# A change to a kernel

A Trainium2 kernel in raw Bass. Each change is traced through the code before it is run; then its result is given, and at the end why.

## The inputs

From the reference program:

~~~python
kernel_name = 'mk_gnn_preln_d2_gnn_r8_703ef8'
~~~

The reference program's inputs, by name, type and shape:

~~~text
x: float32 [6250, 256]
src: int32 [106250]
dst: int32 [106250]
edge_weight: float32 [106250]
L0_gnn_ln6_g: float32 [256]
L0_gnn_ln6_b: float32 [256]
L0_gnn_W6: float32 [256, 256]
L0_gnn_b6: float32 [256]
L0_gnn_ln7_g: float32 [256]
L0_gnn_ln7_b: float32 [256]
L0_gnn_W7: float32 [256, 256]
L0_gnn_b7: float32 [256]
L0_gnn_Wp: float32 [256, 256]
L0_gnn_bp: float32 [256]
L1_gnn_gat_W: float32 [256, 256]
L1_gnn_att_src: float32 [4, 64]
L1_gnn_att_dst: float32 [4, 64]
L1_gnn_gat_bias: float32 [256]
L1_gnn_prelu1_a: float32 [256]
L1_gnn_Wq: float32 [256, 256]
L1_gnn_bq: float32 [256]
L1_gnn_Wk: float32 [256, 256]
L1_gnn_bk: float32 [256]
L1_gnn_Wv: float32 [256, 256]
L1_gnn_bv: float32 [256]
L1_gnn_Wskip: float32 [256, 256]
L1_gnn_bskip: float32 [256]
L1_gnn_prelu2_a: float32 [256]
~~~

## The kernel

This version passes the check below. Parts that the changes do not touch are left out, as marked.

~~~python
from contextlib import ExitStack
import concourse.bass as bass
from concourse import mybir
F32 = mybir.dt.float32
I32 = mybir.dt.int32
I16 = mybir.dt.int16
ALU = mybir.AluOpType
ACT = mybir.ActivationFunctionType
P = 128
N = 6250
E = 106250
D = 256
H = 4
HC = D // H
U = 8
GE = U * P
NG = -(-E // GE)
NC = NG * U
NT = -(-N // P)
NP = NT * P
# ... lines 21 to 23 left out
AGW = 264
UW = 16
GW = UW * P
NGW = NC // UW
NBW = 4
QW = 4
NLOOP = 8
# ... lines 31 to 34 left out
NCH = -(-NC // P)
TABLE_BITS = (1 << 14) - 1
TABLE_FITS = "the table is worked out from the group's own destinations"
WINDOW_FITS = "a group's windows end less than P nodes after the next group's first node"
class Shared:
    pass
class Tally:
    def __init__(self, eng, sem):
        self.eng, self.sem, self.base, self.k = eng, sem, 0, 0
    def at(self, base):
        self.base, self.k = base, 0
    def chain(self, ins):
        self.k += 1
        ins.then_inc(self.sem, 1)
        self.eng.wait_ge(self.sem, self.base + self.k)
        return ins
def load_pack(nc, m, eng, g):
    both = eng.value_load(m.ctw[0:1, bass.ds(g * TW + TW - 1, 1)]) & TABLE_BITS
    bounded = lambda v, lo, hi: nc.s_assert_within(v, lo, hi, skip_runtime_bounds_check_because=TABLE_FITS)
    return bounded(both & 63, 1, NT), bounded(both >> 6, 0, NT)
# ... lines 55 to 64 left out
def hold(m, eng):
    eng.sem_inc(m.held[str(eng.engine)], 1)
def window_start(nc, d0, i):
    return nc.s_assert_within(d0 + i * P, 0, NP - 1, skip_runtime_bounds_check_because=WINDOW_FITS)
def load_wide(nc, m, eng, g, keys):
    lim = {"d0": (0, 0, N - 1), "nwin": (1, 1, NT), "base": (2, 0, NGW + NT), "last": (3, 0, N - 1), "xb": (4, 0, NT)}
    return [nc.s_assert_within(eng.value_load(m.ctw[0:1, bass.ds(g * TW + k, 1)]) & TABLE_BITS, lo, hi,
                               skip_runtime_bounds_check_because=TABLE_FITS)
            for k, lo, hi in (lim[n] for n in keys)]
def prepare(nc, m, a):
# ... lines 75 to 77 left out
    B = P // A
    LB = 7
    NLB = NT // LB
    HG = NGW // 2
    assert NTB * TB == NGW and NLB * LB == NT and HG * 2 == NGW
    with ExitStack() as c:
        sb = lambda n, s, d=F32: c.enter_context(nc.sbuf_tensor("in_" + n, s, d))
        sem = semaphores(nc, c, "in_")
        pt = c.enter_context(nc.psum_tensor("in_ps", [P, 4, 512], F32))
        psW = c.enter_context(nc.psum_tensor("in_psW", [TB * A, 2, 512], F32))
        psX, psD = (c.enter_context(nc.psum_tensor("in_" + n, [P, 512], F32)) for n in ("psX", "psD"))
        dstR, loF, hiF = sb("dstR", [P, NC], I32), sb("loF", [P, NC]), sb("hiF", [P, NC])
        lo, hi = sb("lo", [P, 2, UW, TB, B]), sb("hi", [P, 2, UW, TB, A])
        sums, part, acc = sb("sums", [TB * A, NTB, TB, B]), sb("part", [1, HG * P]), sb("acc", [1, NW])
        h = sb("h", [P, NT, D])
# ... lines 93 to 95 left out
        degT, posT, disT = (sb(n, [NT, P]) for n in ("degT", "posT", "disT"))
        dis = sb("dis", [P, NT])
# ... lines 98 to 109 left out
        gw, zrow = sb("gw", [P, 2, D]), sb("zrow", [P, 2, AGW])
# ... lines 111 to 115 left out
        (s_set, s_ld, s_ew, s_seg, s_w, s_v, s_d0, s_rel, s_rel2, s_lo, s_hi, s_mm, s_sums, s_wst, s_tab, s_xo, s_xm, s_acc,
# ... lines 117 to 121 left out
        block = c.enter_context(nc.Block())
        rows = lambda t_: t_[0:NP, :].rearrange("(t p) n -> p t n", p=P)
        batch = lambda j: slice(j * LB, j * LB + LB)
        WLOADS = ((m.w6, "W6T"), (m.w7, "W7T"), (m.wp, "WpT"), (gw, "gat_W"), (gwT, "gat_WT"), (att, "att"),
                  (wqT, "WqT"), (wkb, "WkTb"), (m.wv, "Wv"), (m.wsk, "Wskip"))
        NWL = len(WLOADS) + 2 + len(m.ROWS) + 1
        ON_ACT = (0, 2, 4, 6)
        @block.gpsimd
        def _(pool):
            y = Tally(pool, s_hd)
            nc.gpsimd.iota(m.iota[:], [[1, P]], base=0, channel_multiplier=0, allow_small_or_imprecise_dtypes=True)
            nc.gpsimd.iota(m.iotap[:], [[1, 1]], base=0, channel_multiplier=1, allow_small_or_imprecise_dtypes=True)
# ... lines 134 to 147 left out
                    to = acc[0:1, bass.ds(d0, P)]
                    y.chain(nc.gpsimd.tensor_tensor(to, to, part[0:1, (g % HG) * P:(g % HG) * P + P], ALU.add))
        @block.sync
        def _(sp):
            sp.dma_start(dstR[:], a["dst_cols"]).then_inc(s_ld, 16)
            with nc.allow_non_contiguous_dma(reason="first destination of each group"):
                sp.dma_start(d0w[0:1, 0:NGW], a["ends"][0:1, :, 0]).then_inc(s_ld, 16)
# ... lines 155 to 162 stand in the diff
            with nc.allow_non_contiguous_dma(reason="a column of biases"):
                sp.dma_start(bqc[:], a["bq"].rearrange("(k p) -> p k", p=P)).then_inc(s_w, 16)
            sp.dma_start(m.bsk[:], a["bskip"].rearrange("(a n) -> a n", a=1)).then_inc(s_w, 16)
            sp.wait_ge(s_sums, 2)
            with nc.allow_non_contiguous_dma(reason="the blocks of a group's own rows and columns"):
                for gi in range(TB):
                    sp.dma_start(m.wsum.rearrange("(t g a b) -> g a t b", g=TB, a=A, b=B)[gi],
# ... lines 170 to 173 left out
            for t_, n in ((m.t3, AGW), (m.xa, D), (m.sk, D), (m.t2, D), (m.x1, RW), (m.t4, RW), (m.qk, RW)):
# ... lines 175 to 185 left out
            sp.dma_start(places[:, 0:NC // P, :], rr[:, 0:NC // P, :]).then_inc(s_st, 16)
            sp.dma_start(places[0:NC % P, NC // P, :], rr[0:NC % P, NC // P, :]).then_inc(s_st, 16)
            for j in range(NLB):
                if j in ON_ACT:
                    sp.wait_ge(s_sca, ON_ACT.index(j) + 1)
                else:
                    sp.wait_ge(s_scd, j - (j + 1) // 2 + 1)
                sp.dma_start(rows(m.t1)[:, batch(j), :], h[:, batch(j), :]).then_inc(s_st, 16)
# ... lines 194 to 197 left out
        def _(dve):
# ... lines 199 to 203 left out
            nc.vector.memset(m.relW[:, NC:NC + UW], -1.0)
            nc.vector.memset(m.wF[:, NC:NC + UW], 0.0)
# ... lines 206 to 208 left out
            y.chain(nc.vector.tensor_tensor(grp(m.relW[:, 0:NC]), grp(loF[:]),
                                            pt[:, 3, 0:NGW].unsqueeze(2).broadcast_to([P, NGW, UW]), ALU.subtract))
            y.chain(nc.vector.tensor_copy(dstR[:], m.relW[:, 0:NC]))
            y.chain(nc.vector.tensor_scalar(dstR[:], dstR[:], 4, None, ALU.arith_shift_right))
            y.chain(nc.vector.tensor_copy(hiF[:], dstR[:]))
            y.chain(nc.vector.scalar_tensor_tensor(loF[:], hiF[:], -float(B), m.relW[:, 0:NC], ALU.mult, ALU.add))
            dve.wait_ge(s_set, 1)
            for t in range(NTB):
                each = lambda t_, n: t_[:, t * TB * UW:(t + 1) * TB * UW].rearrange("p (g u) -> p u g", u=UW).unsqueeze(3).broadcast_to([P, UW, TB, n])
                upto = lambda n: m.iota[:, 0:n].unsqueeze(1).unsqueeze(1).broadcast_to([P, UW, TB, n])
# ... lines 219 to 224 left out
                nc.vector.tensor_tensor(hi[:, t % 2], hi[:, t % 2], each(m.wF[:, 0:NC], A), ALU.mult).then_inc(s_hi, 1)
# ... lines 226 to 248 left out
            nc.vector.tensor_scalar(m.steps[:], m.iota[:, 0:NT], float(P), None, ALU.mult)
            nc.vector.memset(m.rcolW[:, NGW:NGW + 1], 0.0)
            y.chain(nc.vector.tensor_scalar(m.first[:], m.iota[:, 0:NT], 0.0, None, ALU.is_equal))
# ... lines 252 to 257 left out
            with dve.If(total > 0):
                with dve.Fori(0, NGW) as g:
                    d0, nwin, xb = load_wide(nc, m, dve, g, ("d0", "nwin", "xb"))
                    hold(m, dve)
                    with dve.If(nwin > 1):
                        with dve.Fori(1, nwin) as i:
                            e1 = xb + i
                            nc.vector.tensor_copy(wx[:], m.wF[:, bass.ds(g * UW, UW)])
# ... lines 266 to 269 left out
                            for u in range(UW):
                                last = nc.vector.tensor_scalar(ohx[:, u * P:u * P + P], m.iota[:], relz[:, u:u + 1], None, ALU.is_equal)
# ... lines 272 to 295 left out
            def affine(j):
                dve.wait_ge(s_nrm2, j + 1)
                y.chain(nc.vector.tensor_tensor(h[:, batch(j), :], h[:, batch(j), :],
                                                m.row("g6").unsqueeze(1).broadcast_to([P, LB, D]), ALU.mult))
                nc.vector.tensor_tensor(h[:, batch(j), :], h[:, batch(j), :],
                                        m.row("c6").unsqueeze(1).broadcast_to([P, LB, D]), ALU.add).then_inc(s_gc, 1)
            dve.wait_ge(s_w, 16 * NWL)
# ... lines 303 to 324 left out
            nc.vector.tensor_copy(dis[:], psD[:, 0:NT]).then_inc(s_dd, 1)
            dve.wait_ge(s_dd, 1)
            dve.wait_ge(s_gc, NLB)
            for j in range(NLB):
                if j not in ON_ACT:
                    nc.vector.tensor_tensor(h[:, batch(j), :], h[:, batch(j), :],
                                            dis[:, batch(j)].unsqueeze(2).broadcast_to([P, LB, D]), ALU.mult).then_inc(s_scd, 1)
            dve.wait_ge(s_ew, 32)
            rel, lastE = grp(m.relW[:, 0:NC]), grp(m.lastE[:])
# ... lines 334 to 366 left out
        def _(pe):
# ... lines 368 to 404 left out
            pe.wait_ge(s_w, 16 * NWL)
# ... lines 406 to 412 left out
            nc.tensor.transpose(psD[:, 0:NT], disT[:], m.ident[0:NT, 0:NT]).then_inc(s_dT, 1)
# ... lines 414 to 423 left out
        def _(act):
            for j in range(NLB):
                act.dma_start(h[:, batch(j), :], rows(a["x"])[:, batch(j), :]).then_inc(s_x[j], 16)
# ... lines 427 to 439 left out
            def first_half(j):
                normalise(j, 0, ACT.Relu, s_nm1, s_nrm1)
                act.wait_ge(s_nrm1, j + 1)
                act.dma_start(rows(m.h0)[:, batch(j), 0:D], h[:, batch(j), :]).then_inc(s_h0[j], 16)
# ... lines 444 to 463 left out
            with nc.allow_non_contiguous_dma(reason="a column of the records"):
                act.dma_start(rows(m.h0)[:, :, D], dis[:]).then_inc(s_col, 16)
# ... lines 466 to 471 left out
def gcn_layer(nc, m, tag, layer):
# ... lines 473 to 475 left out
    LD = 32 if layer == 1 else 48
    ST = 32
    KN = 9 if layer == 1 else 5
    with ExitStack() as c:
        sb = lambda n, s, d=F32: c.enter_context(nc.sbuf_tensor(tag + n, s, d))
        sem = semaphores(nc, c, tag)
        psb = lambda n: c.enter_context(nc.psum_tensor(tag + n, [P, 512], F32))
        G = sb("G", [P, NBW, UW, D])
        oh, scol = sb("oh", [P, UW, P]), sb("scol", [P, 1])
# ... lines 485 to 492 left out
        ps, psT, psO, psP, psG = (psb(n) for n in ("ps", "psT", "psO", "psP", "psG"))
        s_g = [[sem(f"gath{b}{q}") for q in range(UW // QW)] for b in range(NBW)]
# ... lines 495 to 500 left out
        def _(pool):
            nc.gpsimd.memset(stage[:], 0.0).then_inc(s_zero, 1)
            for g in range(NGW):
                b = g % NBW
                if g >= NBW:
                    pool.wait_ge(s_done, g - NBW + 1)
                for u in range(UW):
                    pool.indirect_dma_start(G[:, b, u, :], None, table, IOA(ap=m.srcI[:, g * UW + u:g * UW + u + 1],
                                                                            axis=0)).then_inc(s_g[b][u // QW], 16)
        @block.sync
        def _(sp):
# ... lines 512 to 535 left out
            with sp.Fori(0, NGW) as k:
                d0, last = load_wide(nc, m, sp, k, ("d0", "last"))
                nwin, past = load_pack(nc, m, sp, k)
# ... lines 539 to 548 left out
        def _(dve):
            y = Tally(dve, s_chain)
            def spread(k, w, q):
                dve.wait_ge(s_ohu, w * UW + (q + 1) * QW)
                hold(m, dve)
                for u in range(q * QW, q * QW + QW):
                    nc.vector.tensor_scalar(oh[:, u, :], m.iota[:], relx[:, u:u + 1], wx[:, u:u + 1],
                                            ALU.is_equal, ALU.mult).then_inc(s_oh, 1)
            def node(n, between):
# ... lines 558 to 561 left out
                if layer == 2:
                    nc.vector.tensor_tensor(xb[:], xin[:], m.row("bp"), ALU.add)
# ... lines 564 to 581 left out
                if layer == 1:
# ... lines 583 to 587 left out
                    y.chain(nc.vector.tensor_tensor(nb[:], nb[:], m.row("g7"), ALU.mult))
                    nc.vector.scalar_tensor_tensor(o2[:], m.row("c7"), dis, nb[:], ALU.mult, ALU.add).then_inc(s_res, 1)
# ... lines 590 to 596 left out
            with dve.Fori(0, NGW) as k:
                nwin, past = load_pack(nc, m, dve, k)
                base = past + k
                with dve.Fori(0, nwin) as i:
                    w = base + i
                    y.at(w * KN)
                    y.chain(nc.vector.tensor_copy(wx[:], m.wF[:, bass.ds(k * UW, UW)]))
# ... lines 604 to 607 left out
                    def between():
                        nc.vector.tensor_tensor(scol[:], m.rcolW[:, bass.ds(k, 1)], m.first[:, bass.ds(i, 1)],
# ... lines 610 to 617 left out
        def _(pe):
# ... lines 619 to 628 left out
            def step(n, j):
# ... lines 630 to 633 left out
                if layer == 2:
                    if j == 2:
                        turn(n, o1, s_hid, s_turn2)
                    if j == 3:
                        multiply(n, 1, psP, m.wp, D, s_lt2, s_prod2)
                    if j == 4:
                        turn(n, nb, s_nrm, s_turn3)
                    if j == 5:
                        multiply(n, 2, psG, m.gw, AGW, s_lt3, s_prod3)
# ... lines 643 to 645 left out
            with pe.Fori(0, NGW // NBW) as t:
                for b in range(NBW):
                    nwin, past = load_pack(nc, m, pe, t * NBW + b)
                    base = past + (t * NBW + b)
                    with pe.Fori(0, nwin) as i:
                        w = base + i
                        for u in range(UW):
# ... lines 653 to 657 left out
                            if u == UW - 1:
                                pe.wait_ge(s_scol, w + 1)
                                nc.tensor.matmul(ps[0:1, 0:D], scol[:], stage[:], start=False, stop=False)
                            if u % QW == 0:
                                pe.wait_ge(s_g[b][u // QW], t * (16 * QW) + 16 * QW)
                                pe.wait_ge(s_oh, w * UW + u + QW)
                            last = nc.tensor.matmul(ps[:, 0:D], oh[:, u, :], G[:, b, u, :], start=(u == 0), stop=(u == UW - 1))
                            if u % QW == QW - 1 and u < UW - 1:
                                last.then_inc(s_ohu, QW)
                        last.then_inc(s_ohu, QW)
# ... lines 668 to 673 left out
        def _(act):
# ... lines 675 to 687 left out
            def result(n):
# ... lines 689 to 692 left out
                nc.scalar.activation(t3[:], psG[:, 0:AGW], ACT.Copy, scale=rd[:, 0:1]).then_inc(s_res, 1)
            act.wait_ge(s_zero, 1)
            act.sem_inc(s_ev, 1)
            with act.Fori(0, NGW) as k:
                nwin, past = load_pack(nc, m, act, k)
                base = past + k
                with act.Fori(0, nwin) as i:
# ... lines 700 to 703 left out
                    nc.scalar.activation(stage[:], ps[:, 0:D], ACT.Copy).then_inc(s_ev, 1)
# ... lines 705 to 711 left out
def gat_layer(nc, m):
    tag = "g3_"
    LD, ST, NQ = 16, 48, UW // QW
    GL = UW * 16
    SW = HC + 1
    with ExitStack() as c:
        sb = lambda n, s, d=F32: c.enter_context(nc.sbuf_tensor(tag + n, s, d))
# ... lines 719 to 725 stand in the diff
        L, F, W, M, W2 = (sb(n, [P, H, UW]) for n in ("L", "F", "W", "M", "W2"))
        T, z, mkx = sb("T", [P, 2, H, UW]), sb("z", [P, H, UW + 1]), sb("mkx", [P, 2, H, UW])
        run, In, Lb, Out = sb("run", [H, P + 1]), sb("In", [H, P]), sb("Lb", [H, P + 1]), sb("Out", [H, P])
        pf, rec, e = sb("pf", [1, H]), sb("rec", [P, AGW]), sb("e", [P, 2, H])
        v, v2, t4, lt, q_ = sb("v", [P, D]), sb("v2", [P, D]), sb("t4r", [P, RW]), sb("lt", [P, 2, P]), sb("q", [P, RW])
        skip = sb("skip", [P, D])
        mx, ls, m2, ab, sm, rs = (sb(n, [P, H]) for n in ("mx", "ls", "m2", "ab", "sm", "rs"))
        psA, psP, ps, psN, psO, psR = (psb("psA", [P, 512]), psb("psP", [P, 512]), psb("ps", [P, 512]), psb("psN", [P, 512]),
# ... lines 734 to 738 left out
        s_g = [sem(f"gath{b}") for b in range(NBW)]
# ... lines 740 to 742 left out
        (s_zero, s_relx, s_oh, s_hT, s_pa, s_aq, s_pw, s_agx, s_ev, s_scol, s_pf, s_mkx, s_L, s_F, s_s1, s_rt, s_run, s_Lb, s_In,
         s_s2, s_cpy, s_bt, s_edge, s_W2, s_M, s_z, s_exp, s_lastM, s_gp, s_xch, s_xoh, s_xpa, s_xpu, s_xwin, s_own,
         s_node, s_ex, s_exn, s_e, s_used, s_red, s_x1, s_turn, s_lt, s_prod, s_res, s_st) = (sem(n) for n in (
             "zero", "relx", "oh", "hT", "pa", "aq", "pw", "agx", "ev", "scol", "pf", "mkx", "L", "F", "s1", "rt", "run", "Lb", "In",
             "s2", "cpy", "bt", "edge", "W2", "M", "z", "exp", "lastM", "gp", "xch", "xoh", "xpa", "xpu", "xwin", "own",
             "node", "ex", "exn", "e", "used", "red", "x1", "turn", "lt", "prod", "res", "st"))
        block = c.enter_context(nc.Block())
        heads = lambda t_: t_.rearrange("p u (h c) -> p u h c", h=H)
        uh = lambda t_: t_.rearrange("p h u -> p u h")
        flat = lambda t_: t_.rearrange("p h u -> p (h u)")
# ... lines 753 to 765 stand in the diff
                return True, True, True
            return k < NGW, k >= 1, k + 1 < NGW
        @block.gpsimd
        def _(pool):
            nc.gpsimd.memset(run[:], -BIG)
            nc.gpsimd.memset(Lb[:], -BIG)
            nc.gpsimd.memset(t4[:], 1.0)
            nc.gpsimd.memset(stage[:], 0.0).then_inc(s_zero, 1)
            for g in range(NGW):
                b = g % NBW
                if g >= NBW:
                    pool.wait_ge(s_gp, (g - NBW + 1) * NQ)
# ... lines 778 to 781 left out
        def _(sp):
# ... lines 783 to 796 left out
            def places(k, b):
                sp.dma_start(relb[:, b % 2, :], m.relrow[bass.ds(k * (UW * P), UW * P)].partition_broadcast(P)).then_inc(s_rb[b % 2], 16)
            def window(k, r):
                d0, = load_wide(nc, m, sp, k, ("d0",))
                sp.dma_start(win[:, r, :], m.t3[bass.ds(d0, P), ROW:AGW]).then_inc(s_win[r], 16)
            def row_masks(k, r):
                sp.dma_start(mkr[:, r, :], m.rmask[bass.ds(k * (3 * (P + 1)), 3 * (P + 1))].partition_broadcast(H)).then_inc(s_mk[r], 16)
            def body(k, kq, kh, b, past):
                logits, agg, lead = parts(k)
                if lead:
                    if agg:
                        sp.wait_ge(s_s2, k)
                        hold(m, sp)
                    row_masks(k + 1, (b + 1) % 2)
                if not isinstance(k, int) or k + 2 < NGW:
                    sp.wait_ge(s_pa, k + 1)
                    hold(m, sp)
                    window(k + 2, b % 2)
                if logits:
                    d0, = load_wide(nc, m, sp, k, ("d0",))
                    nwin, xb = load_pack(nc, m, sp, k)
                    with sp.If(nwin > 1):
                        with sp.Fori(1, nwin) as i:
                            sp.wait_ge(s_xpa, xb + i)
                            hold(m, sp)
                            sp.dma_start(winx[:], m.t3[bass.ds(window_start(nc, d0, i), P), ROW:AGW]).then_inc(s_xwin, 16)
                if not isinstance(k, int) or k + 2 < NGW:
                    sp.wait_ge(s_s1, k + 1)
                    hold(m, sp)
                    places(k + 2, b)
                if agg:
                    d0, last = load_wide(nc, m, sp, k - 1, ("d0", "last"))
                    nwin, xb = load_pack(nc, m, sp, k - 1)
                    base = xb + (k - 1)
                    turn(base, d0, last)
                    with sp.If(nwin > 1):
                        with sp.Fori(1, nwin) as i:
                            turn(base + i, window_start(nc, d0, i), window_start(nc, d0, i - 1))
# ... lines 835 to 840 left out
            load(0)
            passes(sp, body)
            base, last = load_wide(nc, m, sp, NGW, ("base", "last"))
            store(base, last)
            sp.wait_ge(s_st, (base + 2) * ST)
            hold(m, sp)
        @block.vector
# ... lines 848 to 858 stand in the diff
                hold(m, dve)
                nc.vector.tensor_scalar(ohT[:, q * QW:q * QW + QW, :].rearrange("p u e -> p (u e)"),
                                        relb[:, b % 2, q * QW * P:(q + 1) * QW * P], m.iotap[:, 0:1], None,
                                        ALU.is_equal).then_inc(s_hT, 1)
            def extra_turned(b, i, fill):
                nc.vector.tensor_scalar(ohT[:].rearrange("p u e -> p (u e)"), relb[:, b % 2, :], m.steps[:, bass.ds(i, 1)],
                                        m.iotap[:, 0:1], ALU.subtract, ALU.is_equal).then_inc(s_xoh, 1)
                dve.wait_ge(s_xoh, fill + 1)
                hold(m, dve)
            def extra_hot(k, i, fill, ch):
                nc.vector.tensor_scalar(relz[:], cols(m.relW, k), m.steps[:, bass.ds(i, 1)], None, ALU.subtract).then_inc(s_xch, 1)
                dve.wait_ge(s_xch, ch + 1)
                for u in range(UW):
                    last = nc.vector.tensor_scalar(ohT[:, u, :], m.iota[:], relz[:, u:u + 1], None, ALU.is_equal)
# ... lines 873 to 876 left out
            def node_maxima(n):
# ... lines 878 to 883 left out
                nc.vector.tensor_tensor(ls[:], mine[:, :, HC], rec[:, ROW:AGW], ALU.add).then_inc(s_node, 1)
# ... lines 885 to 887 left out
                y.chain(nc.vector.tensor_tensor(mx[:], mx[:], stage[:, ROW:AGW], ALU.add))
# ... lines 889 to 891 left out
            def node_factors(n):
# ... lines 893 to 899 left out
                nc.vector.tensor_tensor(e[:], e[:], rs[:].unsqueeze(1).broadcast_to([P, 2, H]), ALU.mult).then_inc(s_e, 1)
            def node_rows(n):
# ... lines 902 to 912 left out
                y.chain(nc.vector.tensor_tensor(v[:], v[:], m.row("gat_bias"), ALU.add))
            def node_prelu(n):
                dve.wait_ge(s_st, n * ST + ST)
                hold(m, dve)
                nc.vector.scalar_tensor_tensor(t4[:, 0:D], v[:], 0.0, m.row("prelu1"), ALU.min, ALU.mult).then_inc(s_x1, 1)
# ... lines 918 to 925 left out
            def logits_more(k, b, nwin, xb, xb1):
                hold(m, dve)
                with dve.If(nwin > 1):
                    with dve.Fori(1, nwin) as i:
# ... lines 930 to 938 left out
            def aggregate_more(k, nwin, xb, filled, scored):
                hold(m, dve)
                with dve.If(nwin > 1):
                    with dve.Fori(1, nwin) as i:
# ... lines 943 to 948 left out
            def weigh(b, q):
                us = slice(q * QW, q * QW + QW)
                part = lambda t_: heads(t_[:, :, 0:ROW])[:, us, :, 0:HC]
                nc.vector.tensor_tensor(part(Gp[:, b % 2]), part(G[:, b]), uh(p)[:, us].unsqueeze(3).broadcast_to([P, QW, H, HC]),
                                        ALU.mult).then_inc(s_gp, 1)
            def body(k, kq, kh, b, past):
# ... lines 955 to 958 left out
                if agg:
                    nwin1, xb1 = past or load_pack(nc, m, dve, k - 1)
# ... lines 961 to 971 left out
                if lead:
                    dve.wait_ge(s_oh, k * NQ + NQ)
# ... lines 974 to 986 left out
                if lead:
# ... lines 988 to 990 left out
                    for q in range(NQ):
# ... lines 992 to 1016 left out
                if lead:
                    dve.wait_ge(s_relx, k + 2)
                    for q in range(NQ):
                        one_hot(k + 1, b + 1, q)
                if logits:
# ... lines 1022 to 1024 left out
                    nc.vector.tensor_tensor(T[:], edge.unsqueeze(2).broadcast_to([P, 2, H, UW]),
                                            psB.unsqueeze(3).broadcast_to([P, 2, H, UW]), ALU.add).then_inc(s_edge, 1)
# ... lines 1027 to 1043 left out
                if logits:
                    if not (isinstance(k, int) and k < 2):
                        dve.wait_ge(s_aq, (k - 1) * NQ)
# ... lines 1047 to 1049 left out
                    nc.vector.tensor_tensor(Gp[:, r, :, ROW:AGW], uh(M[:]),
                                            cols(m.lastE, k).unsqueeze(2).broadcast_to([P, UW, H]), ALU.mult).then_inc(s_lastM, 1)
                    dve.wait_ge(s_exp, k + 1)
                    hold(m, dve)
                    for q in range(NQ):
# ... lines 1055 to 1060 left out
            for q in range(NQ):
                turned_hot(0, 16, q)
            for q in range(NQ):
                one_hot(0, 0, q)
            passes(dve, body)
# ... lines 1066 to 1068 left out
        def _(pe):
            def score(k, kh, b, q):
                if q == 0:
                    pe.wait_ge(s_win[b % 2], kh * 16 + 16)
                pe.wait_ge(s_hT, k * NQ + q + 1)
                hold(m, pe)
                for u in range(q * QW, q * QW + QW):
                    last = nc.tensor.matmul(psA[:, u * H:u * H + H], ohT[:, u, :], win[:, b % 2, :], start=True, stop=True)
                if q == NQ - 1:
                    last.then_inc(s_pa, 1)
            def node_turn(n):
# ... lines 1080 to 1084 left out
                nc.tensor.matmul(psW[:], m.ident[:], m.rows[:, 0:2, :], start=True, stop=True)
# ... lines 1086 to 1094 left out
            def body(k, kq, kh, b, past):
                logits, agg, lead = parts(k)
                b1 = (b - 1) % 2
                nwin1, xb1, n1 = 1, 0, 0
                if agg:
                    nwin1, xb1 = past or load_pack(nc, m, pe, k - 1)
                    n1 = xb1 + (k - 1)
                def add(q):
                    if q == 0:
                        pe.wait_ge(s_ev, n1 + 1)
                        pe.wait_ge(s_pw, k)
                    pe.wait_ge(s_gp, (k - 1) * NQ + q + 1)
                    hold(m, pe)
                    for u in range(q * QW, q * QW + QW):
                        if u == UW - 1:
                            pe.wait_ge(s_scol, k)
# ... lines 1111 to 1117 stand in the diff
                    hold(m, pe)
                    nc.tensor.matmul(psF, m.ones[0:1, :], pf[:], start=True, stop=True).then_inc(s_pf, 1)
                    nc.tensor.matmul(psW[:], m.ident[:], m.rows[:, 0:2, :], start=True, stop=True)
                nwin, xb = load_pack(nc, m, pe, k)
                if logits:
                    with pe.If(nwin > 1):
                        with pe.Fori(1, nwin) as i:
# ... lines 1125 to 1129 left out
                            for u in range(UW):
                                last = nc.tensor.matmul(psA[:, u * H:u * H + H], ohT[:, u, :], winx[:], start=True, stop=True)
# ... lines 1132 to 1139 left out
                if agg:
                    for q in range(1, NQ):
# ... lines 1142 to 1147 left out
                if lead:
                    for q in range(NQ):
                        score(k + 1, kh + (b % 2), b + 1, q)
                if logits:
                    nc.tensor.matmul(psW[:], m.ident[:], m.rows[:, 0:2, :], start=True, stop=True)
# ... lines 1153 to 1155 left out
                if agg:
                    with pe.If(nwin1 > 1):
                        with pe.Fori(1, nwin1) as i:
# ... lines 1159 to 1161 left out
                            for u in range(UW):
                                last = nc.tensor.matmul(ps[:, 0:AGW], ohT[:, u, :], Gp[:, b1, u, :], start=(u == 0), stop=(u == UW - 1))
# ... lines 1164 to 1167 left out
            for q in range(NQ):
                score(0, 0, 0, q)
            passes(pe, body)
# ... lines 1171 to 1174 left out
        def _(act):
# ... lines 1176 to 1195 left out
            def finish(n):
                act.wait_ge(s_red, n + 1)
                hold(m, act)
                nc.scalar.activation(stage[:], ps[:, 0:AGW], ACT.Copy).then_inc(s_ev, 1)
            def masks(k):
                nc.scalar.activation(mkx[:], m.mk01[:, bass.ds(k, 1)].rearrange("p a j u -> p (a j) u")
                                     .unsqueeze(2).broadcast_to([P, 2, H, UW]), ACT.Copy).then_inc(s_mkx, 1)
            def body(k, kq, kh, b, past):
                logits, agg, lead = parts(k)
                nwin1, xb1, n1 = 1, 0, 0
                if agg:
                    nwin1, xb1 = past or load_pack(nc, m, act, k - 1)
                    n1 = xb1 + (k - 1)
                nwin, xb = load_pack(nc, m, act, k)
                if agg:
                    node_exp(n1)
                if lead:
                    act.wait_ge(s_s1, k + 1)
                    hold(m, act)
                    masks(k + 1)
                if agg:
                    node_own(n1)
                if logits:
                    act.wait_ge(s_z, k + 1)
                    if agg:
                        act.wait_ge(s_pf, k)
                    hold(m, act)
                    nc.scalar.activation(p, z[:, :, 0:UW], ACT.Exp)
                    nc.scalar.activation(pf[:], z[0:1, :, UW], ACT.Exp).then_inc(s_exp, 1)
                    if not (isinstance(k, int) and k < 2):
                        act.wait_ge(s_aq, (k - 1) * NQ)
                    if agg:
                        act.wait_ge(s_agx, xb1 + 1)
                    hold(m, act)
                    nc.scalar.activation(heads(Gp[:, b % 2, :, 0:ROW])[:, :, :, HC], uh(z[:, :, 0:UW]), ACT.Exp).then_inc(s_pw, 1)
                if agg:
                    act.wait_ge(s_aq, k * NQ)
                    finish(n1)
                if agg:
                    node_evict(n1)
                    node_result(n1)
                    with act.If(nwin1 > 1):
                        with act.Fori(1, nwin1) as i:
                            node_exp(n1 + i)
                            node_own(n1 + i)
                            act.wait_ge(s_agx, xb1 + i + 1)
                            hold(m, act)
                            finish(n1 + i)
                            node_evict(n1 + i)
                            node_result(n1 + i)
                return nwin, xb
# ... lines 1247 to 1249 left out
            passes(act, body)
# ... lines 1251 to 1255 left out
def transformer_layer(nc, m):
    tag = "g4_"
    LD, ST, NQ = 32, 16, UW // QW
    GL = QW * 16
    with ExitStack() as c:
        sb = lambda n, s, d=F32: c.enter_context(nc.sbuf_tensor(tag + n, s, d))
        sem = semaphores(nc, c, tag)
        psb = lambda n, s: c.enter_context(nc.psum_tensor(tag + n, s, F32))
        G = sb("G", [P, NBW, UW, RW])
        oh, ohT, ohx = sb("oh", [P, 4, UW, P]), sb("ohT", [P, UW, P]), sb("ohx", [P, UW, P])
# ... lines 1266 to 1275 left out
        psA, ps, psN, psO, psR = (psb("psA", [P, 2, 512]), psb("ps", [P, 2, 512]), psb("psN", [P, 512]),
                                   psb("psO", [P, 512]), psb("psR", [P, 512]))
        psB, psF = psR[:, 256:258], psR[:, 272:273]
        s_g = [[sem(f"gath{b}{q}") for q in range(NQ)] for b in range(NBW)]
# ... lines 1280 to 1290 left out
        def passes(eng, body):
            past = None, None
            for k in range(3):
                past = past[1], body(k, k // NBW, k // 2, k % NBW, past[0])
            with nc.Fori(0, (NGW - 4) // NLOOP, engines=bass.OrderedEngineSet([eng.engine]), hint_back_edge=True) as t:
                past = None, None
                for j in range(3, 3 + NLOOP):
                    past = past[1], body(t * NLOOP + j, t * (NLOOP // NBW) + j // NBW, t * (NLOOP // 2) + j // 2, j % NBW, past[0])
            past = None, None
            for k in range((NGW - 4) // NLOOP * NLOOP + 3, NGW + 2):
                past = past[1], body(k, k // NBW, k // 2, k % NBW, past[0])
# ... lines 1302 to 1307 left out
        def _(pool):
# ... lines 1309 to 1311 left out
            for g in range(NGW):
                b = g % NBW
                if g >= NBW:
                    pool.wait_ge(s_ok, g - NBW + 1)
                for u in range(UW):
                    if g >= NBW and u % QW == 0:
                        pool.wait_ge(s_aq, (g - NBW) * NQ + u // QW + 1)
                    pool.indirect_dma_start(G[:, b, u, :], None, m.t4, IOA(ap=m.srcI[:, g * UW + u:g * UW + u + 1],
                                                                           axis=0)).then_inc(s_g[b][u // QW], 16)
        @block.sync
        def _(sp):
# ... lines 1323 to 1338 left out
            def places(k, b):
                sp.dma_start(relb[:, b % 4, :], m.relrow[bass.ds(k * (UW * P), UW * P)].partition_broadcast(P)).then_inc(s_rb[b % 4], 16)
            def body(k, kq, kh, b, past):
                logits, chain, agg, lead = parts(k)
                if lead:
                    if not (isinstance(k, int) and k < 3):
                        sp.wait_ge(s_s1, k - 2)
                        hold(m, sp)
                    places(k + 1, b + 1)
                    if agg or chain:
                        sp.wait_ge(s_pa, k * UW)
                        hold(m, sp)
                    window(k + 1, (b + 1) % 2)
                if logits:
                    if agg:
                        sp.wait_ge(s_s2, k - 1)
                        hold(m, sp)
                    sp.dma_start(mkr[:, b % 2, :], m.rmask[bass.ds(k * (3 * (P + 1)), 3 * (P + 1))]
                                 .rearrange("(a n) -> a n", a=1)).then_inc(s_mk[b % 2], 16)
                    d0, = load_wide(nc, m, sp, k, ("d0",))
                    nwin, xb = load_pack(nc, m, sp, k)
                    with sp.If(nwin > 1):
                        with sp.Fori(1, nwin) as i:
                            sp.wait_ge(s_xpa, (xb + i - 1) * UW + 1)
                            hold(m, sp)
                            sp.dma_start(winx[:], m.qk[bass.ds(window_start(nc, d0, i), P), :]).then_inc(s_xwin, 16)
                if agg:
                    d0, last = load_wide(nc, m, sp, k - 2, ("d0", "last"))
                    nwin, xb = load_pack(nc, m, sp, k - 2)
                    base = xb + (k - 2)
                    turn(base, d0, last)
                    with sp.If(nwin > 1):
                        with sp.Fori(1, nwin) as i:
                            turn(base + i, window_start(nc, d0, i), window_start(nc, d0, i - 1))
# ... lines 1373 to 1383 left out
        def _(dve):
# ... lines 1385 to 1420 left out
            def node_base(n):
# ... lines 1422 to 1424 left out
                nc.vector.scalar_tensor_tensor(base_[:], m.row("bv"), an[:, D:RW], skip[:], ALU.mult, ALU.add).then_inc(s_base, 1)
# ... lines 1426 to 1430 left out
            def node_halves(n):
# ... lines 1432 to 1435 left out
                nc.vector.scalar_tensor_tensor(v[:], v[:], 0.0, m.row("prelu2"), ALU.min, ALU.mult).then_inc(s_out, 1)
# ... lines 1437 to 1496 left out
            def edges(k):
                dve.wait_ge(s_bt, k + 1)
                hold(m, dve)
                nc.vector.tensor_tensor(T[:], m.mkFL[:, bass.ds(k, 1)].rearrange("p a j u -> p (a j) u"),
                                        psB.unsqueeze(2).broadcast_to([P, 2, UW]), ALU.add).then_inc(s_edge, 1)
# ... lines 1502 to 1519 left out
            def body(k, kq, kh, b, past):
# ... lines 1521 to 1532 left out
                for u in range(UW):
# ... lines 1534 to 1541 left out
                    if lead:
                        if u % QW == 0 and not (isinstance(k, int) and k < 3):
                            dve.wait_ge(s_aq, (k - 3) * NQ + q + 1)
# ... lines 1545 to 1560 left out
                    if lead and u == 7:
                        dve.wait_ge(s_oh, (k + 1) * NQ)
# ... lines 1563 to 1609 left out
        def _(pe):
# ... lines 1611 to 1622 left out
            def body(k, kq, kh, b, past):
                logits, chain, agg, lead = parts(k)
                b2, r, r1 = (b - 2) % NBW, b % 2, (b - 1) % 2
                nwin2, xb2, n2 = 1, 0, 0
                if agg:
                    nwin2, xb2 = past or load_pack(nc, m, pe, k - 2)
                    n2 = xb2 + (k - 2)
                nwin, xb = load_pack(nc, m, pe, group(k))
                def score(u):
                    if u % QW == 0:
                        pe.wait_ge(s_hT, k * NQ + u // QW + 1)
                    if u >= 2 or not (isinstance(k, int) and k == 0):
                        pe.wait_ge(s_pu, k * UW + u - 1)
                    nc.tensor.matmul(psA[:, u % 2, 0:RW], ohT[:, u, :], win[:, r, :], start=True, stop=True).then_inc(s_pa, 1)
                def add(u):
                    if u % QW == 0:
                        pe.wait_ge(s_gp, (k - 2) * NQ + u // QW + 1)
                    if u == UW - 1:
# ... lines 1641 to 1643 left out
                        nc.tensor.matmul(ps[0:1, r, 0:RW], scol[:, b % 2:b % 2 + 1], stage[:], start=False, stop=False)
                    last = nc.tensor.matmul(ps[:, r, 0:RW], oh[:, b2, u, :], G[:, b2, u, :], start=(u == 0), stop=(u == UW - 1))
                    if u % QW == QW - 1:
                        last.then_inc(s_aq, 1)
# ... lines 1648 to 1682 left out
                if logits:
                    with pe.If(nwin > 1):
                        with pe.Fori(1, nwin) as i:
# ... lines 1686 to 1696 left out
                if agg:
                    with pe.If(nwin2 > 1):
                        with pe.Fori(1, nwin2) as i:
# ... lines 1700 to 1704 left out
                            for u in range(UW):
                                last = nc.tensor.matmul(ps[:, r, 0:RW], ohx[:, u, :], G[:, b2, u, :], start=(u == 0), stop=(u == UW - 1))
# ... lines 1707 to 1711 left out
            passes(pe, body)
# ... lines 1713 to 1716 left out
        def _(act):
# ... lines 1718 to 1721 left out
            def finish(n, r):
                act.wait_ge(s_x1, n + 1)
                hold(m, act)
                nc.scalar.activation(stage[:], ps[:, r, 0:RW], ACT.Copy).then_inc(s_ev, 1)
            def weigh(us, src, r, s_to):
                for u in us:
                    last = nc.scalar.activation(src[:, u, :], src[:, u, :], ACT.Copy, scale=p[:, r, u:u + 1])
                last.then_inc(s_to, 1)
            def weigh_quad(q, b, r):
                weigh(range(q * QW, q * QW + QW), oh[:, b], r, s_gp)
            def body(k, kq, kh, b, past):
                logits, chain, agg, lead = parts(k)
                b1, r1, r = (b - 1) % 4, (b - 1) % 2, b % 2
                xb2 = 0
                if agg:
                    nwin2, xb2 = past or load_pack(nc, m, act, k - 2)
                    n2 = xb2 + (k - 2)
                nwin, xb = load_pack(nc, m, act, group(k))
                if agg:
                    node(n2)
                if chain:
                    act.wait_ge(s_z, k)
                    if not (isinstance(k, int) and k < 3):
                        act.wait_ge(s_pf, k - 2)
                    hold(m, act)
                    nc.scalar.activation(p[:, r1], z[:], ACT.Exp).then_inc(s_exp, 1)
                    act.wait_ge(s_exp, k)
                    hold(m, act)
                    weigh_quad(0, b1, r1)
                    weigh_quad(1, b1, r1)
                if chain:
                    weigh_quad(2, b1, r1)
                    weigh_quad(3, b1, r1)
                if agg:
                    act.wait_ge(s_aq, (k - 1) * NQ)
                    finish(n2, r)
                if agg:
                    with act.If(nwin2 > 1):
                        with act.Fori(1, nwin2) as i:
                            act.wait_ge(s_xoh, xb + nwin - 1 + xb2 + i)
                            hold(m, act)
                            weigh(range(UW), ohx, r, s_xop)
                            node(n2 + i)
                            act.wait_ge(s_agx, xb2 + i + 1)
                            hold(m, act)
                            finish(n2 + i, r)
                return nwin, xb
            act.wait_ge(s_zero, 1)
            act.sem_inc(s_ev, 1)
            passes(act, body)
            base, = load_wide(nc, m, act, NGW, ("base",))
            node(base)
def build(nc, a, out):
# ... lines 1775 to 1781 stand in the diff
        m.mk01, m.mkFL = sb("mk01", [P, NGW, 2, UW]), sb("mkFL", [P, NGW, 2, UW])
        m.steps, m.rcolW = sb("steps", [P, NT]), sb("rcolW", [P, NGW + 1])
# ... lines 1784 to 1791 stand in the diff
        m.h0, m.x1 = dram("h0", (NW, RW)), dram("x1", (NW, RW))
        m.wsum, m.degd = dram("wsum", (NGW * P,)), dram("degd", (NP,))
        m.t3, m.t4, m.qk = dram("t3", (NW, AGW)), dram("t4", (NW, RW)), dram("qk", (NW, RW))
        m.rmask = dram("rmask", (NGW * 3 * (P + 1),))
        m.relrow = nc.dram_tensor("relrow", (NCH * P * P,), I16, kind="Internal").ap()
        m.held = {str(e.engine): c.enter_context(nc.semaphore(f"held{k}"))
# ... lines 1798 to 1809 stand in the diff
    import numpy as np
    import concourse.bacc as bacc
    from concourse.bass_utils import run_bass_kernel_spmd as run
    i = {k: np.asarray(v) for k, v in inputs.items()}
    L0 = lambda n: i["L0_gnn_" + n]
    L1 = lambda n: i["L1_gnn_" + n]
    pad = NC * P - E
# ... lines 1817 to 1819 left out
    cols = lambda v: np.ascontiguousarray(v.reshape(NGW, P, UW).transpose(1, 0, 2).reshape(P, NC))
    per = lambda v, e: v.reshape(NGW, P, UW)[:, :, e]
    after = per(dst[2:], UW - 1).copy()
# ... lines 1823 to 1828 left out
    arrays = {
# ... lines 1830 to 1834 left out
        "bq": L1("bq"), "bv": L1("bv"), "bskip": L1("bskip"),
        "g6": L0("ln6_g"), "c6": L0("ln6_b"), "b6": L0("b6"), "g7": L0("ln7_g"), "c7": L0("ln7_b"), "b7": L0("b7"),
        "bp": L0("bp"), "gat_bias": L1("gat_bias"), "prelu1": L1("prelu1_a"), "prelu2": L1("prelu2_a"),
# ... lines 1838 to 1844 left out
~~~

## The check

Each version is built for the chip and then run in the instruction-level simulator with its race detector on. The run must end, and the outputs must be finite and agree with the reference within bounds. A version can fail by a data race, a semaphore race, a deadlock, NaN or inf, wrong values, a read of memory that it has not written, or a refusal by the build. The simulator fills memory that was never written with NaN and refuses most reads of bytes that still belong to an earlier tile.

## Change 1, to the kernel above

~~~diff
--- before.py
+++ after.py
@@ -155,8 +155,8 @@
             sp.dma_start(m.wF[:, 0:NC], a["w_cols"]).then_inc(s_ld, 16)
             sp.dma_start(nxtI[:], a["next_cols"]).then_inc(s_ew, 16)
             sp.dma_start(endI[:], a["ends"].rearrange("k g p -> g k p")).then_inc(s_ew, 16)
-            for k, n in enumerate(m.ROWS):
-                sp.dma_start(m.rows[:, k, :], a[n].partition_broadcast(P)).then_inc(s_w, 16)
+            for n in m.ROWS:
+                sp.dma_start(m.row(n), a[n].partition_broadcast(P)).then_inc(s_w, 16)
             sp.dma_start(m.srcI[:], a["src_cols"]).then_inc(s_w, 16)
             for t_, n in WLOADS:
                 sp.dma_start(t_[:], a[n].rearrange("(k p) n -> p k n", p=P)).then_inc(s_w, 16)
@@ -719,7 +719,7 @@
         sem = semaphores(nc, c, tag)
         psb = lambda n, s: c.enter_context(nc.psum_tensor(tag + n, s, F32))
         G, Gp = sb("G", [P, NBW, UW, AGW]), sb("Gp", [P, 2, UW, AGW])
-        oh, ohT = sb("oh", [P, 2, UW, P]), sb("ohT", [P, UW, P])
+        oh, ohT = sb("oh", [P, NBW, UW, P]), sb("ohT", [P, UW, P])
         relx, relz, scol, stage = sb("relx", [P, UW]), sb("relz", [P, UW]), sb("scol", [P, H]), sb("stage", [P, AGW])
         win, winx, mkr = sb("win", [P, 2, H]), sb("winx", [P, H]), sb("mkr", [H, 2, 3 * (P + 1)])
         relb = sb("relb", [P, 2, UW * P], I16)
@@ -753,13 +753,15 @@
         cols = lambda t_, k: t_[:, bass.ds(k * UW, UW)]
         KN = 9
         def passes(eng, body):
-            body(0, 0, 0, 0, None)
-            with nc.Fori(0, (NGW - 1) // NLOOP, engines=bass.OrderedEngineSet([eng.engine]), hint_back_edge=True) as t:
+            past = None
+            for k in range(3):
+                past = body(k, k // NBW, k // 2, k % NBW, past)
+            with nc.Fori(0, (NGW - 6) // NLOOP, engines=bass.OrderedEngineSet([eng.engine]), hint_back_edge=True) as t:
                 past = None
-                for j in range(1, NLOOP + 1):
+                for j in range(3, NLOOP + 3):
                     past = body(t * NLOOP + j, t * (NLOOP // NBW) + j // NBW, t * (NLOOP // 2) + j // 2, j % NBW, past)
             past = None
-            for k in range((NGW - 1) // NLOOP * NLOOP + 1, NGW + 1):
+            for k in range((NGW - 6) // NLOOP * NLOOP + 3, NGW + 1):
                 past = body(k, k // NBW, k // 2, k % NBW, past)
         def parts(k):
             if not isinstance(k, int):
@@ -848,11 +850,11 @@
         def _(dve):
             y = Tally(dve, s_node)
             def one_hot(k, b, q):
-                if not (isinstance(k, int) and k < 2):
-                    dve.wait_ge(s_aq, (k - 2) * NQ + q + 1)
+                if not (isinstance(k, int) and k < NBW):
+                    dve.wait_ge(s_aq, (k - NBW) * NQ + q + 1)
                     hold(m, dve)
                 us = slice(q * QW, q * QW + QW)
-                nc.vector.tensor_tensor(oh[:, b % 2, us, :], m.iota[:].unsqueeze(1).broadcast_to([P, QW, P]),
+                nc.vector.tensor_tensor(oh[:, b % NBW, us, :], m.iota[:].unsqueeze(1).broadcast_to([P, QW, P]),
                                         relx[:, us].unsqueeze(2).broadcast_to([P, QW, P]), ALU.is_equal).then_inc(s_oh, 1)
             def turned_hot(b, value, q):
                 dve.wait_ge(s_rb[b % 2], value)
@@ -1111,7 +1113,7 @@
                             for h in range(H):
                                 nc.tensor.matmul(ps[0:1, h * SW:h * SW + SW], scol[:, h:h + 1], stage[:, h * SW:h * SW + SW],
                                                  start=False, stop=False)
-                        last = nc.tensor.matmul(ps[:, 0:AGW], oh[:, b1, u, :], Gp[:, b1, u, :], start=(u == 0), stop=(u == UW - 1))
+                        last = nc.tensor.matmul(ps[:, 0:AGW], oh[:, (b - 1) % NBW, u, :], Gp[:, b1, u, :], start=(u == 0), stop=(u == UW - 1))
                     last.then_inc(s_aq, 1)
                 if agg:
                     pe.wait_ge(s_exp, k)
@@ -1775,7 +1777,8 @@
     with ExitStack() as c:
         sb = lambda n, s, d=F32: c.enter_context(nc.sbuf_tensor(n, s, d))
         m = Shared()
-        m.ROWS = ("g6", "c6", "b6", "g7", "c7", "b7", "bp", "gat_bias", "prelu1", "prelu2", "bv")
+        m.ROWS = ("gat_bias", "prelu1", "prelu2", "bv", "g6", "c6", "b6", "g7", "c7", "b7", "bp")
+        m.LATER = 4
         m.ident, m.ones, m.iota = sb("ident", [P, P]), sb("ones", [P, P]), sb("iota", [P, P])
         m.iotap, m.eps = sb("iotap", [P, 1]), sb("eps", [P, 1])
         m.srcI, m.relW = sb("srcI", [P, NC], I32), sb("relW", [P, NC + UW])
@@ -1784,8 +1787,8 @@
         m.ctw = sb("ctw", [1, NGW * TW + TW], I32)
         m.wv, m.wsk = (sb(n, [P, 2, D]) for n in ("wv", "wsk"))
         m.bsk = sb("bsk", [1, D])
-        m.rows = sb("rows", [P, len(m.ROWS), D])
-        m.row = lambda n: m.rows[:, m.ROWS.index(n), :]
+        m.rows = sb("rows", [P, m.LATER, D])
+        m.row = lambda n: m.rows[:, m.ROWS.index(n), :] if n in m.ROWS[:m.LATER] else m.early[:, m.ROWS.index(n) - m.LATER, :]
         dram = lambda n, s: nc.dram_tensor(n, s, F32, kind="Internal").ap()
         m.x, m.out = a["x"], out
         m.xa, m.t1, m.t2, m.sk = (dram(n, (NW, D)) for n in ("xa", "t1", "t2", "sk"))
@@ -1798,12 +1801,16 @@
                   for k, e in enumerate((nc.sync, nc.scalar, nc.vector, nc.tensor, nc.gpsimd))}
         with ExitStack() as first:
             sb = lambda n, s, d=F32: first.enter_context(nc.sbuf_tensor(n, s, d))
-            m.lastE, m.wF, m.first = sb("lastE", [P, NC]), sb("wF", [P, NC + UW]), sb("first", [P, NT])
-            m.w6, m.w7, m.wp = (sb(n, [P, 2, D]) for n in ("w6", "w7", "wp"))
+            m.lastE = sb("lastE", [P, NC])
             m.gw, m.wqk, m.bqk = sb("gw", [P, 2, AGW]), sb("wqk", [P, 2, D + 1]), sb("bqk", [1, D + 1])
-            prepare(nc, m, a)
-            gcn_layer(nc, m, "g1_", 1)
-            gcn_layer(nc, m, "g2_", 2)
+            with ExitStack() as convolutions:
+                sb = lambda n, s, d=F32: convolutions.enter_context(nc.sbuf_tensor(n, s, d))
+                m.early = sb("early", [P, len(m.ROWS) - m.LATER, D])
+                m.wF, m.first = sb("wF", [P, NC + UW]), sb("first", [P, NT])
+                m.w6, m.w7, m.wp = (sb(n, [P, 2, D]) for n in ("w6", "w7", "wp"))
+                prepare(nc, m, a)
+                gcn_layer(nc, m, "g1_", 1)
+                gcn_layer(nc, m, "g2_", 2)
             gat_layer(nc, m)
         transformer_layer(nc, m)
 def kernel(**inputs):
~~~

### Trace

1. The diff in order.
 - `prepare`, sync: the row loads go through `m.row(n)`, still 16 on `s_w` each.
 - `gat_layer`: `oh` goes from 2 slots to NBW = 4.
 - `passes`: three peeled trips, a loop over j = 3..10, and a tail from a new start.
 - `one_hot`: slot `b % NBW`, wait on `s_aq` moved from group k-2 to k-4, skipped for int k < 4.
 - PE `add`: reads `oh[:, (b - 1) % NBW]`; `Gp` keeps `b1`.
 - `build`: `m.ROWS` reordered, `m.rows` holds 4 rows, `m.early` the other 7; `wF`, `first`, `w6`, `w7`, `wp` and `early` live in an inner stack closed before `gat_layer`.

2. Sizes: E / 1024 gives NG = 104, so NC = 832, NGW = 52, NT = 49 and NQ = 4.

3. Row loads. `m.row("gat_bias")` is index 0 of `m.rows` and `m.row("bv")` is index 3. `m.row("g6")` has ROWS index 4, so it lands at early 0, and `bp` at early 6 of 7. Eleven DMAs still raise `s_w`, and `NWL = len(WLOADS) + 2 + len(m.ROWS) + 1` still counts eleven. `m.early` is assigned before `prepare` runs, and the lambda resolves it when called. Every row is written under its own name.

4. Does a later layer read a row that now lives in `early`? The gat lines name `gat_bias` and `prelu1`; the transformer names `bv` and `prelu2`. All four are kept. `g6`, `c6`, `g7`, `c7` and `bp` appear only in `prepare` and the GCN layers. The PE filler `m.rows[:, 0:2, :]` still gives 512 columns, now gat_bias and prelu1, written and finite, into `psW`. No printed line reads past row 3 of `m.rows`.

5. Are the other released tensors read in gat? The printed gat lines use `m.lastE`, `m.relW`, `m.steps`, `m.mk01`, `m.iota`, `m.iotap`, `m.rmask`, `m.srcI`; none names `wF`, `first`, `w6`, `w7` or `wp`. `lastE`, `gw`, `wqk` and `bqk` stay in the outer stack. Some gat lines that build `scol` are left out, so a use of `m.first` there cannot be excluded by print. The printed use of `m.first` for `scol` belongs to `gcn_layer`.

6. Space in bytes per partition during gat. `oh` grows from 2·16·128·4 = 16384 to 32768, an increase of 16384. Released: seven rows 7168, `wF` 848·4 = 3392, `first` 196, three weights 3·2048 = 6144, together 16900. The gat peak falls by 516. In `prepare` and the GCN layers, rows 4096 plus early 7168 equal the old 11264. The transformer drops 7168. No layer grows.

7. Do gat's buffers overwrite `early` or the weights while GCN 2 still reads them? The reused bytes are read within GCN 2's own Block, and gat's per-layer tensors already reuse the GCN layer's scoped tensors. The same layer boundary covers the newly released bytes; its construction is not printed apart from `nc.Block()` entered on each layer's stack.

8. Trips of `passes`. Peeled k = 0, 1, 2. The loop runs (52 - 6) // 8 = 5 trips, t = 0..4, j = 3..10, so k = 3..42. The tail is range(43, 53), so 43..52. All 53 bodies run once. At t = 0, j = 10: k = 10, kq = 2, kh = 5, b = 2, matching 10 // 4, 10 // 2 and 10 % 4. At t = 1, j = 3: k = 11, kq = 2, kh = 4 + 1 = 5, b = 3. At t = 4, j = 10: k = 42, kq = 10, kh = 21, b = 2. Looped bodies take all of `parts` as true, and 42 + 2 < 52 makes the sync prefetches legal. In the tail, `k + 2 < NGW` stops at k = 49, giving group 51.

9. Int guards at the peeled trips. At k = 1, `k < 2` skips a wait of (1 - 1)·4 = 0, no loss. At k = 2 the waits ask for `s_aq` ≥ 4, group 0. `past` is carried from body 0 to bodies 1 and 2, as the tail already carries it; loop and tail each begin with None and reload.

10. Slots of `oh`. Body k calls `one_hot(k + 1, b + 1, q)`. Bodies 0, 1, 2 fill slots 1, 2, 3 with no wait; the preamble fills slot 0. Body 3 fills group 4 in slot 4 % 4 = 0 after `s_aq` ≥ q + 1, meaning quad q of group 0 is consumed. Body 42 fills group 43 in slot 3 after `s_aq` ≥ 39·4 + q + 1, group 39, the slot's previous holder. Body 50 fills group 51 in slot 3 after group 47. On PE, body k aggregates group k-1 at (b - 1) % 4: k = 4 gives slot 3, group 3. Reader and writer agree.

11. PE needs a one-hot to be ready. Does it still have that order? Body k's DVE waits `s_oh` ≥ k·NQ + NQ before its lead work, then does the gated weighting; PE waits `s_gp` ≥ (k-1)·4 + q + 1 for group k-1, raised by `weigh` after those one-hots on the in-order vector queue. Closed by `s_oh` together with `s_gp`.

12. Did the earlier wait protect something besides `oh`? In body k the former wait reached group k-1; now it reaches group k-3. `Gp` has two slots: DVE has its own `dve.wait_ge(s_aq, (k - 1) * NQ)`, covering group k-2, and ACT has the same wait before its `Gp` columns. `relx` is held by `s_oh` and `s_relx`, neither changed.

13. `scol` has one slot. PE reads it at u = 15 of group k-2 in body k-1; DVE rewrites it for body k. The former one-hot wait in body k-1 covered group k-2, so is anything left? PE issues `matmul(psF, ...)` with `then_inc(s_pf, 1)` in body k, after all of body k-1's adds, and the Trainium skill states that matmuls start and complete in program order. A DVE wait on `s_pf` ≥ k would therefore imply the old read is over. The DVE line that waits is left out; PE's own `pe.wait_ge(s_scol, k)` comes after that matmul, which fits this order.

14. Deadlock: every moved wait asks for an earlier value than before, and the peeled bodies issue the same increments. No new cycle can arise. Removed `hold` calls in the early bodies only drop increments of `m.held`, on which no printed line waits.

15. The riskiest new access is the DVE write of `oh` slot (k + 1) % 4, closed by `dve.wait_ge(s_aq, (k - NBW) * NQ + q + 1)`; next is the lost transitive order on `scol`, which `s_pf` probably supplies. Space shrinks and names resolve. The forecast is that the version passes, with residual risk in the unseen `scol` lines.

Verdict before the run: it passes the check (chance of passing: 83 in 100).

### Result

The version passed the check.

## Why change 1 passed

A near version was refused by the build:

~~~text
AssertionError: ran out of SBUF while allocating tensor g3_lt (dt.float32[128, 2, 128]); need 1024B, have 700B (base=228644, top=229344)
  line 1846, in kernel: build(nc, aps, out)
  line 1810, in build: gat_layer(nc, m)
  line 730, in gat_layer: v, v2, t4, lt, q_ = sb("v", [P, D]), sb("v2", [P, D]), sb("t4r", [P, RW]), sb("lt", [P, 2, P]), sb("q", [P, RW])
  line 718, in <lambda>: sb = lambda n, s, d=F32: c.enter_context(nc.sbuf_tensor(tag + n, s, d))
~~~

From that version to this one (the hunks that bear on the fault; one other is left out):

~~~diff
--- before.py
+++ after.py
@@ -156,6 +156,6 @@
             sp.dma_start(nxtI[:], a["next_cols"]).then_inc(s_ew, 16)
             sp.dma_start(endI[:], a["ends"].rearrange("k g p -> g k p")).then_inc(s_ew, 16)
-            for k, n in enumerate(m.ROWS):
-                sp.dma_start(m.rows[:, k, :], a[n].partition_broadcast(P)).then_inc(s_w, 16)
+            for n in m.ROWS:
+                sp.dma_start(m.row(n), a[n].partition_broadcast(P)).then_inc(s_w, 16)
             sp.dma_start(m.srcI[:], a["src_cols"]).then_inc(s_w, 16)
             for t_, n in WLOADS:
@@ -1776,5 +1778,6 @@
         sb = lambda n, s, d=F32: c.enter_context(nc.sbuf_tensor(n, s, d))
         m = Shared()
-        m.ROWS = ("g6", "c6", "b6", "g7", "c7", "b7", "bp", "gat_bias", "prelu1", "prelu2", "bv")
+        m.ROWS = ("gat_bias", "prelu1", "prelu2", "bv", "g6", "c6", "b6", "g7", "c7", "b7", "bp")
+        m.LATER = 4
         m.ident, m.ones, m.iota = sb("ident", [P, P]), sb("ones", [P, P]), sb("iota", [P, P])
         m.iotap, m.eps = sb("iotap", [P, 1]), sb("eps", [P, 1])
@@ -1785,6 +1788,6 @@
         m.wv, m.wsk = (sb(n, [P, 2, D]) for n in ("wv", "wsk"))
         m.bsk = sb("bsk", [1, D])
-        m.rows = sb("rows", [P, len(m.ROWS), D])
-        m.row = lambda n: m.rows[:, m.ROWS.index(n), :]
+        m.rows = sb("rows", [P, m.LATER, D])
+        m.row = lambda n: m.rows[:, m.ROWS.index(n), :] if n in m.ROWS[:m.LATER] else m.early[:, m.ROWS.index(n) - m.LATER, :]
         dram = lambda n, s: nc.dram_tensor(n, s, F32, kind="Internal").ap()
         m.x, m.out = a["x"], out
@@ -1803,4 +1806,5 @@
             with ExitStack() as convolutions:
                 sb = lambda n, s, d=F32: convolutions.enter_context(nc.sbuf_tensor(n, s, d))
+                m.early = sb("early", [P, len(m.ROWS) - m.LATER, D])
                 m.wF, m.first = sb("wF", [P, NC + UW]), sb("first", [P, NT])
                 m.w6, m.w7, m.wp = (sb(n, [P, 2, D]) for n in ("w6", "w7", "wp"))
~~~

The rule, from the message, is that every tensor alive during `gat_layer` must fit in SBUF. `sb("oh", [P, NBW, UW, P])` takes 32768 bytes per partition instead of 16384. Against the kernel before the change, the near version gave back only `wF` (3392), `first` (196) and three weights (6144), 9732 in all, so gat grew by 6652. It stopped at `g3_lt`: "need 1024B, have 700B", 324 bytes short with more tensors still to come.

The lines that differ move seven rows, 7 · 256 · 4 = 7168 bytes, into `m.early`, in the stack that closes before `gat_layer`. Gat then stands 516 bytes below the original. `m.row(n)` sends each load to the right tensor, and the four rows read later come first in `m.ROWS`, so `m.LATER = 4` keeps them.

The slot itself was the other risk. From group 4 on, group k goes to `oh[:, b % NBW, us, :]` after `dve.wait_ge(s_aq, (k - NBW) * NQ + q + 1)`, which shows quad q of the slot's last holder consumed, and PE reads `(b - 1) % NBW`. `Gp`, still two slots, keeps its own `dve.wait_ge(s_aq, (k - 1) * NQ)`. The build refused the near version, so its waits were not run.

On a chip. No chip run of this version is shown, and a pass in the simulator leaves that open.

The trace in hindsight. The forecast was right. Steps 6 and 10 decided it: 16384 bytes added against 16900 released, and the slot wait on group k - 4.

Step 11 is false at the last two trips: "Body k's DVE waits `s_oh` ≥ k·NQ + NQ" stands under `if lead:`, so bodies 51 and 52 have no such wait. Body 50's asks for 204, groups 0 to 50; for group 51's one-hots the printed lines leave only the order of the vector queue. Step 5 is false in one name: no printed gat line uses `m.srcI`; the lines after the gather's `pool.wait_ge(s_gp, (g - NBW + 1) * NQ)` are left out. `m.srcI` is not among the released tensors, so the verdict does not turn on it.

Step 7 rested on an unprinted layer boundary, step 5 on left-out `scol` lines, and steps 13 and 15 on a guess about `s_pf`. The pass settles for the simulator that no read of unwritten or released bytes was refused and that no race on `scol` was reported. It does not name the line that orders `scol`.

To carry over. When a buffer gains slots, add up the bytes alive in that layer against those released before it, and check that every row still read later stays in the tensor that survives. Then match the shortened wait to the slot's previous holder.
